# A change to a kernel

A Trainium2 kernel in raw Bass. Each change is traced through the code before it is run; then its result is given, and at the end why.

## The inputs

From the reference program:

~~~python
kernel_name = 'mk_gnn_resnorm_d4_gnn_r64_650d6b'
~~~

The reference program's inputs, by name, type and shape:

~~~text
x: float32 [100000, 48]
src: int32 [25000]
dst: int32 [25000]
edge_attr_40: float32 [25000, 40]
edge_type_8: int32 [25000]
edge_weight: float32 [25000]
edge_weight1: float32 [25000, 1]
node_type_119: int32 [100000]
node_vec: float32 [100000]
L0_gnn_W1: float32 [48, 40]
L0_gnn_b1: float32 [48]
L0_gnn_W2: float32 [48, 48]
L0_gnn_b2: float32 [48]
L0_gnn_emb: float32 [119, 32]
L0_gnn_adaptW: float32 [32, 32]
L0_gnn_gamma: float32 [48]
L0_gnn_beta: float32 [48]
L1_gnn_lap_coefs: float32 [11]
L1_gnn_mf_weights: float32 [1, 11, 1]
L2_gnn_W: float32 [48, 48]
L2_gnn_b: float32 [48]
L3_gnn_weight1: float32 [8, 48, 48]
L3_gnn_weight2: float32 [8, 48, 48]
L3_gnn_bias1: float32 [48]
L3_gnn_bias2: float32 [48]
~~~

## The kernel

This version passes the check below. Parts that the changes do not touch are left out, as marked.

~~~python
from contextlib import ExitStack
import numpy as np
import concourse.bass as bass
from concourse import mybir
from concourse.alu_op_type import AluOpType as ALU
ACT = mybir.ActivationFunctionType
AX = mybir.AxisListType
F32 = mybir.dt.float32
I32 = mybir.dt.int32
I16 = mybir.dt.int16
BF16 = mybir.dt.bfloat16
RMAX = bass.bass_isa.ReduceOp.max
P = 128
N = 100000
E = 25000
D = 48
# ... lines 17 to 21 left out
CUTOFF = 6.0
EPS = 1e-5
# ... lines 24 to 26 left out
NF = NP // P
# ... lines 28 to 39 left out
CH = 56
NC = NF // CH
PI = float(np.pi)
REFINED = 3
assert NP == P * NF and NF % (2 * CH) == 0 and SINK + GE <= NP
# ... lines 45 to 64 left out
def program(nc, a, out):
    with ExitStack() as ctx:
        def sb(name, shape, dt=F32):
            return ctx.enter_context(nc.sbuf_tensor(name, shape, dt))
# ... lines 69 to 77 left out
        agg0_t = table("agg0_t", NP, AW)
        pow_t = table("pow_t", 4 * NP, D)
        y_t = table("y_t", NP, D)
        agg2_t = table("agg2_t", NP, D)
        agg3_t = table("agg3_t", NP, D)
        x2_t = table("x2_t", NP, D)
        x3_t = table("x3_t", NP, D)
        edge_t = table("edge_t", EP + 1, 4)
        x1_t = pow_t[0:NP, :]
        ident = sb("ident", [P, P])
        iota_lo = sb("iota_lo", [P, LO], I16)
        earlier = sb("earlier", [P, 2, GE])
        zeros = sb("zeros", [P, FILL])
        bias3 = sb("bias3", [P, FILL])
        sink = sb("sink", [P, TB])
        src_i = sb("src_i", [P, T + TB], I32)
        dst_i = sb("dst_i", [P, T + TB], I32)
        src_f = sb("src_f", [P, T])
        dst_f = sb("dst_f", [P, T])
        kind_s = sb("kind_s", [P, T])
        srows = sb("srows", [P, T, 2])
        dist = sb("dist", [P, T])
        cutw = sb("cutw", [P, T])
        norm = sb("norm", [P, T])
        w1t = sb("w1t", [R, D])
        b1c = sb("b1c", [D, 1])
        w2b = sb("w2b", [D + 1, D])
        embt = sb("embt", [G, NEL])
        adwt = sb("adwt", [G, G])
        vmat = sb("vmat", [G, NEL])
        kindm = sb("kindm", [NEL, NEL])
# ... lines 109 to 114 stand in the diff
        wl2 = sb("wl2", [2 * D + 1, 2 * D])
        wr1 = sb("wr1", [D, NREL * D])
        br1 = sb("br1", [P, 3])
        wr2 = sb("wr2", [P, 3 * D])
        relc = sb("relc", [P, 3])
        b3b = sb("b3b", [P, D])
        s_ix = sem("indices_loaded")
        s_w = sem("weights_loaded")
        s_c = sem("constants_made")
        s_z = sem("zeros_made")
        s_agg0 = sem("agg0_cleared")
        s_pow = sem("power_tables_cleared")
        s_y = sem("filter_table_cleared")
        s_agg3 = sem("agg3_cleared")
        def piece(eng, tbl, tile, i, width, done):
            flat = tbl.rearrange("a b -> (a b)").rearrange("(p c) -> p c", p=P)
            eng.dma_start(flat[:, bass.ds(i * width, width)], tile[:, 0:width]).then_inc(done, 16)
        def pieces(tbl, width):
            assert tbl.shape[0] * tbl.shape[1] % (P * width) == 0 and width <= FILL
            return tbl.shape[0] * tbl.shape[1] // (P * width)
        WEIGHTS = [(w1t, "w1t"), (b1c, "b1"), (w2b, "w2b"), (embt, "embt"), (adwt, "adwt"),
                   (gammab, "gamma"), (betab, "beta"), (jac, "jacobi"), (coef[:, 0, :], "lap"),
                   (coef[:, 1, :], "mf"), (wl2, "wl2"), (wr1, "wr1"), (br1, "br1"),
                   (wr2, "wr2"), (relc, "relc"), (b3b, "b3"), (dist, "dist"), (norm, "norm")]
        BROADCAST = ("gamma", "beta", "jacobi", "lap", "mf", "b3")
        SR = 20
        with ExitStack() as ph, nc.Block() as block:
            def tmp(name, shape, dt=F32):
                return ph.enter_context(nc.sbuf_tensor(name, shape, dt))
            digit = tmp("digit", [P, 4, T], I32)
            digit_f = tmp("digit_f", [P, 4, T])
# ... lines 146 to 163 left out
            s_sq = sem("outdegree_root")
# ... lines 165 to 171 left out
            def _(sp):
# ... lines 173 to 182 left out
                for tbl, width, done in early:
                    for i in range(pieces(tbl, width)):
                        if k * T // total > 0:
                            sp.wait_ge(s_hot, k * T // total)
                        piece(sp, tbl, zeros, i, width, done)
# ... lines 188 to 191 left out
                sp.dma_start(indeg_t.rearrange("(h l) c -> h (l c)", h=HI), indeg[:, :]).then_inc(s_st, 16)
                sp.wait_ge(s_st, 32)
            @block.gpsimd
            def _(pool):
                pool.iota(iota_lo[:, :], pattern=[[1, LO]], base=0, channel_multiplier=0).then_inc(s_c, 1)
                pool.memset(ident[:, :], 0.0).then_inc(s_c, 1)
                pool.memset(earlier[:, :, :], 1.0).then_inc(s_c, 1)
                pool.iota(sink[:, :], pattern=[[0, TB // 2], [P, 2]], base=SINK, channel_multiplier=1,
                          allow_small_or_imprecise_dtypes=True).then_inc(s_c, 1)
                pool.wait_ge(s_c, 4)
                pool.affine_select(out=ident[:, :], in_=ident[:, :], compare_op=ALU.not_equal, fill=1.0,
                                   base=0, pattern=[[-1, P]], channel_multiplier=1).then_inc(s_c, 1)
                for u in range(2):
                    pool.affine_select(out=earlier[:, u, :], in_=earlier[:, u, :], compare_op=ALU.is_gt,
                                       fill=0.0, base=u * P, pattern=[[-1, GE]],
                                       channel_multiplier=1).then_inc(s_c, 1)
                with pool.Fori(0, T // (2 * SR)) as i:
                    for h in range(2):
                        pool.wait_ge(s_kst, i * 2 + h + 1)
                        pool.nop(nofuse=True)
                        for u in range(SR):
                            pool.indirect_dma_start(
                                out=ring[:, h, u:u + 1], out_offset=None, in_=a["kind"],
                                in_offset=bass.IndirectOffsetOnAxis(ap=stage[:, h, u:u + 1], axis=0),
                            ).then_inc(s_kg[h], 16)
            @block.vector
            def _(dve):
                n = [0]
                def link(ins):
                    n[0] += 1
# ... lines 222 to 227 stand in the diff
                    link(dve.tensor_scalar(digit[:, j, :], ids[:, 0:T], 10, None, ALU.logical_shift_right))
                    link(dve.tensor_scalar(digit[:, j + 1, :], ids[:, 0:T], LO - 1, None, ALU.bitwise_and))
                link(dve.tensor_copy(digit_f[:, :, :], digit[:, :, :]))
                link(dve.tensor_copy(src_f[:, :], src_i[:, 0:T]))
                link(dve.tensor_copy(dst_f[:, :], dst_i[:, 0:T]))
                dve.wait_ge(s_c, 7)
                dve.sem_inc(s_hotu, TB)
                with dve.Fori(0, NB) as i:
                    for u in range(TB):
                        for j in range(2):
                            if j == 0:
                                dve.wait_ge(s_hotu, i * TB + u + 1)
                            dve.tensor_scalar(hot_hi[:, u, j, :], iota_lo[:, 0:HI],
                                              digit_f[:, 2 * j, bass.ds(i * TB + u, 1)], None, ALU.is_equal)
                            ins = dve.tensor_scalar(hot_lo[:, u, j, :], iota_lo[:, :],
                                                    digit_f[:, 2 * j + 1, bass.ds(i * TB + u, 1)], None,
                                                    ALU.is_equal)
                        ins.then_inc(s_hot, 1)
                dve.wait_ge(s_w, 16 * len(WEIGHTS))
                link(dve.tensor_scalar(cutw[:, :], dist[:, :], CUTOFF, None, ALU.min))
                dve.sem_inc(s_cut, 1)
                dve.wait_ge(s_cut, 2)
                link(dve.tensor_scalar(cutw[:, :], cutw[:, :], 1.0, 0.5, ALU.add, ALU.mult))
                link(dve.tensor_scalar(dist[:, :], dist[:, :], CUTOFF, None, ALU.is_lt))
                link(dve.tensor_tensor(cutw[:, :], cutw[:, :], dist[:, :], ALU.mult))
                dve.wait_ge(s_m, 1)
                dve.tensor_copy(vmat[:, :], mat_p[0:G, 0:NEL]).then_inc(s_mc, 1)
                dve.wait_ge(s_m, 2)
                link(dve.tensor_copy(kindm[:, :], mat2_p[0:NEL, 0:NEL]))
                dve.wait_ge(s_coef, 1)
# ... lines 258 to 271 left out
                dve.sem_inc(s_sq, 1)
# ... lines 273 to 277 left out
                dve.wait_ge(s_sq, 2)
            @block.scalar
            def _(act):
# ... lines 281 to 297 left out
                act.activation(cutw[:, :], cutw[:, :], ACT.Sin, bias=halfpi[:, 0:1],
                               scale=-PI / CUTOFF).then_inc(s_cut, 1)
                act.activation(coef[:, 2, :], coef[:, 0, :], ACT.Tanh).then_inc(s_coef, 1)
                act.wait_ge(s_sq, 1)
                act.activation(srow[:, :, 1:2].rearrange("h l c -> h (l c)"), outdeg[:, :],
                               ACT.Sqrt).then_inc(s_sq, 1)
                act.wait_ge(s_sq, 2)
# ... lines 305 to 326 left out
        def later(i):
            return not isinstance(i, int) or i > 0
# ... lines 329 to 378 left out
        with ExitStack() as ph, nc.Block() as block:
# ... lines 380 to 444 left out
            def _(pool):
                pool.iota(iota_f[:, :], pattern=[[1, NEL]], base=0, channel_multiplier=0,
# ... lines 447 to 450 left out
            def _(act):
                def front(j):
# ... lines 453 to 455 left out
                    act.activation(hid[0:D, :], hid_p[0:D, :], ACT.Silu, bias=b1c[:, 0:1]).then_inc(s_hid, 1)
# ... lines 457 to 530 left out
            def _(dve):
# ... lines 532 to 544 left out
                def matrices(qj, s):
# ... lines 546 to 552 left out
                    for u in range(TB):
                        ins = dve.scalar_tensor_tensor(out=junk[:, u, :], in0=keys[:, s, u // 2, :],
                                                       scalar=src_f[:, bass.ds(j * TB + u, 1)],
                                                       in1=earlier[:, u % 2, :], op0=ALU.is_equal, op1=ALU.mult,
                                                       accum_out=rank[:, u:u + 1])
# ... lines 558 to 565 left out
                def step(q, s):
# ... lines 567 to 575 left out
                    for u in range(TB):
                        ins = dve.scalar_tensor_tensor(out=junk2[:, u, :], in0=iota_f[:, :],
                                                       scalar=kind_d[:, u:u + 1], in1=logit_p[:, s, u, 0:NEL],
                                                       op0=ALU.is_equal, op1=ALU.mult,
                                                       accum_out=logit[:, u:u + 1])
# ... lines 581 to 611 left out
        indeg_n = sb("indeg_n", [P, NF])
        cj_n = sb("cj_n", [P, NF])
        dinv_n = sb("dinv_n", [P, NF])
        none_n = sb("none_n", [P, NF])
        s_ld = [sem(f"nodes_loaded{s}") for s in range(2)]
        def loaded(dense, i):
            return i * 32 + (dense * (16 * NC) + 32)
        def nodes(tbl, c, width):
            return tbl.rearrange("(p f) d -> p (f d)", p=P)[:, bass.ds(c * (CH * width), CH * width)]
        def stream(sp, loads, stores, s_res, s_st):
            def load(c, s, tbl, width, tile):
                sp.dma_start(tile[:, s, :, :].rearrange("p f d -> p (f d)"),
                             nodes(tbl, c, width)).then_inc(s_ld[s], 16)
            def store(c, s):
                sp.wait_ge(s_res, c + 1)
                for tbl, width, tile in stores:
                    sp.dma_start(nodes(tbl, c, width),
                                 tile[:, s, :, :].rearrange("p f d -> p (f d)")).then_inc(s_st[s], 16)
            def step(q, s):
                c = q * 2 + s
                for tbl, width, tile, s_used, late in loads:
                    if late and not later(c) or isinstance(c, int) and c + 2 - late >= NC:
                        continue
                    sp.wait_ge(s_used, c + (1 - late))
                    load(c + (2 - late), (s + late) % 2, tbl, width, tile)
                if later(c):
                    store(c - 1, 1 - s)
            for c in range(2):
                for tbl, width, tile, _, _ in loads:
                    load(c, c, tbl, width, tile)
            chunks(sp, step)
            store(NC - 1, 1)
            for s in range(2):
                sp.wait_ge(s_st[s], 16 * len(stores) * (NC // 2))
        class Norm:
            s_cent = sem("norm_centred")
            s_sq = sem("norm_squared")
# ... lines 649 to 658 stand in the diff
                if k == 0:
                    return c * 2 + self.base if later(c) else self.base + 1
                return c * 2 + (self.base + (2 if isinstance(c, int) and c == NC - 1 else 3))
            def centre(self, dve, c, s, did, need, k):
                need(did(dve.tensor_reduce(self.stat[:, s, 0, :], self.x[:, s, :, :], AX.X, ALU.add)))
                need(did(dve.tensor_scalar(self.stat[:, s, 0, :], self.stat[:, s, 0, :], -1.0 / D, None,
                                           ALU.mult)))
                dve.tensor_tensor(self.x[:, s, :, :], self.x[:, s, :, :],
                                  self.stat[:, s, 0, :].unsqueeze(2).to_broadcast([P, CH, D]),
                                  ALU.add).then_inc(self.s_cent, 1)
            def variance(self, dve, c, s, did, need, k):
                dve.wait_ge(self.s_sq, self.count(c, k))
                need(did(dve.tensor_reduce(self.stat[:, s, 1, :], self.sq[:, s, :, :], AX.X, ALU.add)))
                dve.tensor_scalar(self.stat[:, s, 1, :], self.stat[:, s, 1, :], 1.0 / D, EPS, ALU.mult,
                                  ALU.add).then_inc(self.s_var, 1)
            def scale(self, dve, c, s, did, need, k, out):
                dve.wait_ge(self.s_root, self.count(c, k))
                need(did(dve.reciprocal(self.stat[:, s, 2, :], self.stat[:, s, 2, :])))
                return dve.tensor_tensor(out[:, s, :, :], self.x[:, s, :, :],
                                         self.stat[:, s, 2, :].unsqueeze(2).to_broadcast([P, CH, D]), ALU.mult)
# ... lines 679 to 686 stand in the diff
            step(0, 1)
            first = n[0] if n else 0
            with eng.Fori(1, NC // 2 - 1) as q:
                if n:
                    n[1] = (q - 1) * n[2]
                step(q, 0)
                step(q, 1)
            if n:
                assert n[0] == first + n[2], n[0] - first
                n[:2] = [first, (NC // 2 - 2) * n[2]]
            step(NC // 2 - 1, 0)
            step(NC // 2 - 1, 1)
        def chain_of(dve, s_v, n):
            def did(ins):
                n[0] += 1
                ins.then_inc(s_v, 1)
                return n[0]
            def need(k):
                dve.wait_ge(s_v, n[1] + k)
            return did, need
        with ExitStack() as ph, nc.Block() as block:
            def tmp(name, shape, dt=F32):
                return ph.enter_context(nc.sbuf_tensor(name, shape, dt))
            xin = tmp("d0_x", [P, 2, CH, XW])
            agg = tmp("d0_agg", [P, 2, CH, AW])
            x = tmp("d0_sum", [P, 2, CH, D])
            sq = tmp("d0_sq", [P, 2, CH, D])
# ... lines 714 to 720 stand in the diff
            s_sc = sem("d0_scaled")
            s_aff = sem("d0_gamma_beta")
            s_res = sem("d0_result")
            s_v = sem("d0_chain")
            s_n = sem("node_degrees")
            s_nr = sem("node_roots")
            s_stage = sem("source_index_staged")
            s_got = [sem(f"source_rows_got{h}") for h in range(2)]
            s_kept = sem("source_rows_kept")
            @block.sync
            def _(sp):
                sp.dma_start(indeg_n[:, :], indeg_t.rearrange("(p f) c -> p (f c)", p=P)).then_inc(s_n, 16)
                stream(sp, [(agg0_t, AW, agg, s_aggu, 0), (xz_t.bitcast(F32), XW, xin, s_used, 1)],
                       [(x1_t, D, sq)], s_res, s_st)
            @block.gpsimd
            def _(pool):
                def keep(h, at):
                    pool.nop(nofuse=True)
                    pool.tensor_copy(srows[:, :, :].rearrange("p t c -> p (t c)")[:, at],
                                     ring[:, h, :, :].rearrange("p t c -> p (t c)")).then_inc(s_kept, 1)
                def gather(h, at):
                    pool.nop(nofuse=True)
                    pool.tensor_copy(stage[:, h, :], src_i[:, at]).then_inc(s_stage, 1)
                def fetch(h):
                    pool.nop(nofuse=True)
                    for u in range(SR):
                        pool.indirect_dma_start(
                            out=ring[:, h, u, :], out_offset=None, in_=srow_t,
                            in_offset=bass.IndirectOffsetOnAxis(ap=stage[:, h, u:u + 1], axis=0),
                        ).then_inc(s_got[h], 16)
# ... lines 751 to 766 left out
            def _(act):
                act.wait_ge(s_nr, 1)
                act.activation(cj_n[:, :], cj_n[:, :], ACT.Sqrt).then_inc(s_nr, 1)
                def step(q, s):
                    c = q * 2 + s
                    ln.square(act, c, s, 0)
                    if later(c):
                        ln.square(act, c - 1, 1 - s, 1)
                    ln.root(act, c, s, 0)
                    if later(c):
                        ln.root(act, c - 1, 1 - s, 1)
                    act.wait_ge(s_sc, c + 1)
                    for d in range(D):
                        ins = act.activation(x[:, s, :, d], x[:, s, :, d], ACT.Identity,
                                             bias=betab[:, d:d + 1], scale=gammab[:, d:d + 1])
                    ins.then_inc(s_aff, 1)
                chunks(act, step)
                ln.square(act, NC - 1, 1, 1)
                ln.root(act, NC - 1, 1, 1)
            @block.vector
            def _(dve):
                n = [0, 0, 2 * 13]
                did, need = chain_of(dve, s_v, n)
                def again(c, s):
# ... lines 791 to 793 left out
                    ln.centre(dve, c, s, did, need, 1)
                def finish(c, s):
                    ln.scale(dve, c, s, did, need, 1, sq).then_inc(s_res, 1)
                def step(q, s):
# ... lines 798 to 801 left out
                    need(did(dve.tensor_scalar(stat[:, s, 0, :], agg[:, s, :, D], 1e-8, None, ALU.max)))
                    need(did(dve.reciprocal(stat[:, s, 1, :], stat[:, s, 0, :])))
                    need(did(dve.tensor_tensor(x[:, s, :, :], agg[:, s, :, 0:D],
                                               stat[:, s, 1, :].unsqueeze(2).to_broadcast([P, CH, D]),
# ... lines 806 to 810 left out
                    ln.centre(dve, c, s, did, need, 0)
                    if later(c):
                        again(c - 1, 1 - s)
                    ln.variance(dve, c, s, did, need, 0)
                    if later(c):
                        ln.variance(dve, c - 1, 1 - s, did, need, 1)
                    ln.scale(dve, c, s, did, need, 0, x).then_inc(s_sc, 1)
# ... lines 818 to 827 left out
                again(NC - 1, 1)
                ln.variance(dve, NC - 1, 1, did, need, 1)
                finish(NC - 1, 1)
                dve.wait_ge(s_kept, T // SR)
        with ExitStack() as ph, nc.Block() as block:
# ... lines 833 to 853 left out
            count = tmp("count", [P, 1])
# ... lines 855 to 916 left out
            s_root = sem("p_first_weights")
            H2 = 2
            class Levels:
                def __init__(self, eng, tag):
                    self.eng = eng
                    self.reg = {x: eng.alloc_register(f"{tag}_{x}") for x in ("n", "c", "m", "b")}
                    eng.wait_ge(s_nx, 1)
                    for x, v in (("c", 0), ("b", 0)):
                        eng.reg_mov(self.reg[x], v)
                    self.first = self.sizes()
# ... lines 927 to 947 left out
            def _(pool):
                pool.iota(ebase[:, :], pattern=[[0, 1]], base=TOP - EP, channel_multiplier=T,
                          allow_small_or_imprecise_dtypes=True).then_inc(s_lv, 1)
                pool.iota(edge[:, :, 3:4].rearrange("p t c -> p (t c)"), pattern=[[1, T]], base=0,
# ... lines 952 to 967 left out
                def add(tbl, idx, rows, done, u):
                    pool.indirect_dma_start(
                        out=tbl, out_offset=bass.IndirectOffsetOnAxis(ap=idx[:, u:u + 1], axis=0),
                        in_=rows[:, u, :], in_offset=None, compute_op=ALU.add).then_inc(done, 16)
# ... lines 972 to 976 left out
                def power(k, refine):
# ... lines 978 to 984 left out
                    with pool.Fori(0, n) as i:
# ... lines 986 to 990 left out
                        for g in range(2):
# ... lines 992 to 994 left out
                            for tbl, idx, rows, done, ready, sent in (
# ... lines 996 to 1000 left out
                                pool.wait_ge(done, (c + i) * 64 + 32 * g)
                                pool.nop(nofuse=True)
                                for u in (2 * g, 2 * g + 1):
                                    add(tbl, idx, rows, done, u)
# ... lines 1005 to 1037 left out
            def _(act):
# ... lines 1039 to 1047 left out
                act.wait_ge(s_root, 1)
                act.activation(w_k[:, :], w_k[:, :], ACT.Sqrt).then_inc(s_root, 1)
                def power(k, refine):
# ... lines 1051 to 1056 left out
                    with act.Fori(0, n) as i:
# ... lines 1058 to 1069 left out
                        act.activation(rows_y[:, :, :], sum_p[:, :, 0:D], ACT.Copy,
                                       scale=qcur[:, 0:1]).then_inc(s_ry, 1)
# ... lines 1072 to 1091 left out
            def _(pe):
                pe.wait_ge(s_cnt, 1)
                pe.transpose(cnt_p[0:1, 0:P], count[:, 0:1], ident[:, :]).then_inc(s_cntt, 1)
                lv = Levels(pe, "pe")
                def power(k, refine):
# ... lines 1097 to 1109 left out
                    if refine:
                        pe.wait_ge(s_cnt, k + 2)
                        pe.nop(nofuse=True)
                        pe.transpose(cnt_p[0:1, 0:P], count[:, 0:1], ident[:, :]).then_inc(s_cntt, 1)
# ... lines 1114 to 1120 left out
            def _(dve):
# ... lines 1122 to 1132 left out
                def size_and_sort(k):
                    chain(dve.tensor_scalar(live[:, 0:T], key[:, :], 0.5, None, ALU.is_gt))
                    dve.tensor_reduce(count[:, :], live[:, 0:T], AX.X, ALU.add).then_inc(s_cnt, 1)
# ... lines 1136 to 1197 left out
                dve.reciprocal(w_k[:, :], lst[:, :, 2]).then_inc(s_root, 1)
                dve.wait_ge(s_root, 2)
                def power(k, refine):
# ... lines 1201 to 1211 left out
                    with dve.Fori(0, n) as i:
# ... lines 1213 to 1221 left out
                        for u in range(TB):
                            kg = keys[:, 2 * (u // 2):2 * (u // 2) + 2, :].rearrange("p a b -> p (a b)")
                            ins = dve.scalar_tensor_tensor(out=junk[:, u, :], in0=kg, scalar=dkey[:, u:u + 1],
                                                           in1=earlier[:, u % 2, :], op0=ALU.is_equal,
                                                           op1=ALU.mult, accum_out=rank[:, u:u + 1])
# ... lines 1227 to 1253 left out
                    if refine:
                        with dve.Fori(0, n) as i:
                            resume()
                            for h in range(2):
                                dve.wait_ge(s_fg[h], (c + i) * (16 * H2) + 16 * H2)
                                for u in range(H2):
                                    ins = dve.tensor_scalar(fjunk[:, h, u, :], fring[:, h, u, :], 0.0, 0.0,
                                                            ALU.is_equal, ALU.add, accum_out=fcount[:, h, u:u + 1])
                                chain(ins)
                                dve.sem_inc(s_ff, 1)
                                chain(dve.tensor_copy(zero_in[:, bass.ds(i * TB + h * H2, H2)], fcount[:, h, :]))
                            settle()
                        resume()
                        chain(dve.scalar_tensor_tensor(out=key[:, :], in0=zero_in[:, 0:T], scalar=D - 0.5,
                                                       in1=ttop[:, 0:T], op0=ALU.is_lt, op1=ALU.mult))
                        dve.nop(nofuse=True)
                        chain(dve.tensor_scalar(sizes_f[:, 2:3], sizes_f[:, 0:1],
                                                level[0:1, bass.ds(k + 2 * K, 1)], 1.0, ALU.mult, ALU.max))
                        size_and_sort(k + 1)
                        build(lv.sizes(), c + n)
                        chain(dve.reciprocal(w_k[:, :], lst[:, :, 2]))
                        settle()
                with dve.Fori(0, REFINED) as k:
                    power(k, True)
                with dve.Fori(REFINED, K) as k:
                    power(k, False)
        with ExitStack() as ph, nc.Block() as block:
            def tmp(name, shape, dt=F32):
                return ph.enter_context(nc.sbuf_tensor(name, shape, dt))
            xin = tmp("d1_x", [P, 2, CH, D])
            yin = tmp("d1_y", [P, 2, CH, D])
            x = tmp("d1_sum", [P, 2, CH, D])
# ... lines 1286 to 1292 stand in the diff
            s_v = sem("d1_chain")
            @block.sync
            def _(sp):
                stream(sp, [(x1_t, D, xin, s_used, 0), (y_t, D, yin, s_used, 0)], [(x2_t, D, sq), (agg2_t, D, own)],
                       s_res, s_st)
            @block.scalar
# ... lines 1299 to 1312 stand in the diff
                    dve.tensor_tensor(
                        own[:, s, :, :], sq[:, s, :, :],
                        none_n[:, bass.ds((q * 2 + s) * CH, CH)].unsqueeze(2).to_broadcast([P, CH, D]),
                        ALU.mult).then_inc(s_res, 1)
                def step(q, s):
                    c = q * 2 + s
                    if later(q):
                        dve.wait_ge(s_res, c - 1)
                    dve.wait_ge(s_ld[s], loaded(1, q))
                    need(did(dve.tensor_tensor(
                        yin[:, s, :, :], yin[:, s, :, :],
                        dinv_n[:, bass.ds(c * CH, CH)].unsqueeze(2).to_broadcast([P, CH, D]), ALU.mult)))
                    need(did(dve.scalar_tensor_tensor(
                        out=x[:, s, :, :].rearrange("p f d -> p (f d)"),
# ... lines 1327 to 1341 stand in the diff
            def tmp(name, shape, dt=F32):
                return ph.enter_context(nc.sbuf_tensor(name, shape, dt))
            keys = tmp("e2_keys", [P, 2, TB // 2, GE], I32)
            same = tmp("e2_same", [P, 2, TB, GE])
            junk = tmp("e2_junk", [P, TB, GE])
            rank = tmp("e2_rank", [P, TB])
            sidx = tmp("e2_sidx", [P, 2, TB], I32)
            gidx = tmp("e2_gidx", [P, 2, TB], I32)
            xg = tmp("e2_xg", [P, 2, TB, D])
            msg = tmp("e2_msg", [P, TB, D])
            rows = tmp("e2_rows", [P, 2, TB, D])
            sum_p = ph.enter_context(nc.psum_tensor("e2_sum", [P, TB, 128], F32))
            s_key = [sem(f"e2_keys_loaded{s}") for s in range(2)]
            s_gx = [sem(f"e2_rows_got{s}") for s in range(2)]
            s_gi = sem("e2_gather_index")
            s_same = sem("e2_same")
            s_si = sem("e2_scatter_index")
            s_msg = sem("e2_messages")
            s_sum = sem("e2_sums")
            s_rows = sem("e2_rows_ready")
            s_add = [sem(f"e2_added{s}") for s in range(2)]
            s_v = sem("e2_chain")
            @block.sync
            def _(sp):
                sp.sem_inc(s_same, 1)
                def turn(q):
                    for s in range(2):
                        i = q * 2 + s
                        sp.wait_ge(s_same, i)
                        sp.dma_start(keys[:, s, :, :].rearrange("p a b -> p (a b)"),
                                     a["dst_rows"][bass.ds(i, 1), :].partition_broadcast(P)).then_inc(s_key[s], 16)
# ... lines 1373 to 1414 left out
            def _(dve):
# ... lines 1416 to 1421 left out
                def matrices(qj, s):
# ... lines 1423 to 1429 left out
                    for u in range(TB):
                        ins = dve.scalar_tensor_tensor(out=junk[:, u, :], in0=keys[:, s, u // 2, :],
                                                       scalar=dst_f[:, bass.ds(j * TB + u, 1)],
                                                       in1=earlier[:, u % 2, :], op0=ALU.is_equal, op1=ALU.mult,
                                                       accum_out=rank[:, u:u + 1])
# ... lines 1435 to 1451 left out
                            srows[:, bass.ds(i * TB + u, 1), 1:2].rearrange("p a b -> p (a b)"), None, ALU.mult)
                    chain(ins)
                    dve.sem_inc(s_msg, 1)
                    if exists(i + 1):
                        matrices(q + s, 1 - s)
                matrices(0, 0)
                step(0, 0)
                step(0, 1)
                first = n[0]
                with dve.Fori(1, NB // 2 - 2) as q:
                    n[:] = [first, (q - 1) * (2 * STEPS)]
                    step(q, 0)
                    step(q, 1)
                    assert n[0] == first + 2 * STEPS
                n[:] = [first, (NB // 2 - 3) * (2 * STEPS)]
                for i in range(NB - 4, NB):
                    step(i // 2, i % 2)
                for s in range(2):
                    dve.wait_ge(s_add[s], NB // 2 * 64)
        with ExitStack() as ph, nc.Block() as block:
            def tmp(name, shape, dt=F32):
                return ph.enter_context(nc.sbuf_tensor(name, shape, dt))
            def ptmp(name, shape, dt=F32):
                return ph.enter_context(nc.psum_tensor(name, shape, dt))
            NG = CH // 8
            xin = tmp("d2_x", [P, 2, CH, D])
            agg = tmp("d2_agg", [P, 2, CH, D])
            x = tmp("d2_sum", [P, 2, CH, D])
            sq = tmp("d2_sq", [P, 2, CH, D])
            stat = tmp("d2_stat", [P, 2, 3, CH])
# ... lines 1482 to 1488 stand in the diff
            s_v = sem("d2_chain")
            s_h = sem("d2_h")
            s_ht = sem("d2_turned")
            s_hc = sem("d2_turned_copied")
            s_hw = sem("d2_product")
            s_hr = sem("d2_product_used")
            @block.sync
            def _(sp):
                stream(sp, [(x2_t, D, xin, s_used, 0), (agg2_t, D, agg, s_used, 0)], [(x3_t, D, sq)], s_res, s_st)
            @block.tensor
            def _(pe):
                def turn(c, s, g):
                    if g == 0:
                        pe.wait_ge(s_h, c + 2)
                    if g > 0 or later(c):
                        pe.wait_ge(s_hc, c * NG + g)
                    pe.nop(nofuse=True)
                    for j in range(4):
                        pair = agg[:, s, 8 * g + 2 * j:8 * g + 2 * j + 2, :].rearrange("p f d -> p (f d)")
                        ins = pe.transpose(ht_p[0:2 * D, j * P:(j + 1) * P], pair, ident[:, :])
                    ins.then_inc(s_ht, 1)
                def product(c, s, g):
                    pe.wait_ge(s_hc, c * NG + (g + 1))
                    if later(c):
                        pe.wait_ge(s_hr, c * NG + (g + 1 - NG))
                    pe.nop(nofuse=True)
                    for j in range(4):
                        ins = pe.matmul(hw_p[:, g, 2 * D * j:2 * D * (j + 1)], ht[:, (s + g) % 2, j * P:(j + 1) * P],
                                        wl2[:, :], start=True, stop=True)
                    ins.then_inc(s_hw, 1)
# ... lines 1519 to 1528 left out
            def _(act):
                def step(q, s):
                    c = q * 2 + s
                    for g in range(NG):
# ... lines 1533 to 1536 left out
                        if g == 4 and later(c):
                            ln.square(act, c - 1, 1 - s, 0)
                            ln.root(act, c - 1, 1 - s, 0)
                chunks(act, step)
                ln.square(act, NC - 1, 1, 0)
                ln.root(act, NC - 1, 1, 0)
            @block.vector
            def _(dve):
                n = [0, 0, 2 * 4]
                did, need = chain_of(dve, s_v, n)
                def scaled(q, s):
                    dve.wait_ge(s_ld[s], loaded(2, q))
                    dve.tensor_tensor(
                        agg[:, s, :, :], agg[:, s, :, :],
                        cj_n[:, bass.ds((q * 2 + s) * CH, CH)].unsqueeze(2).to_broadcast([P, CH, D]),
                        ALU.mult).then_inc(s_h, 1)
                def step(q, s):
                    c = q * 2 + s
                    if not isinstance(c, int) or c + 1 < NC:
# ... lines 1556 to 1571 left out
                    ln.centre(dve, c, s, did, need, 0)
                    ln.variance(dve, c, s, did, need, 0)
                    ln.scale(dve, c, s, did, need, 0, sq).then_inc(s_res, 1)
# ... lines 1575 to 1577 left out
        with ExitStack() as ph, nc.Block() as block:
# ... lines 1579 to 1635 left out
            def _(act):
# ... lines 1637 to 1642 left out
                def hidden(j):
                    for b in range(NJ):
                        act.wait_ge(s_hp, j * NJ + (b + 1))
                        act.wait_ge(s_hm, j + 1)
                        act.activation(hr[:, b, :], h_p[:, b, :], ACT.Relu, bias=br1[:, b:b + 1]).then_inc(s_hr, 1)
# ... lines 1648 to 1767 left out
                        masks(q + s, 1 - s)
                        index(q + s, 1 - s)
                    dve.wait_ge(s_sum, i + 2)
                    if later(q):
                        dve.wait_ge(s_add[s], q * 64)
                    dve.tensor_reduce(rows[:, s, :, :],
                                      sum_p[:, :, 0:3 * D].rearrange("p t (k d) -> p t d k", k=3), AX.X,
                                      ALU.add).then_inc(s_rows, 1)
                dve.sem_inc(s_msg, 1)
                dve.sem_inc(s_rows, 1)
                matrices(0, 0)
                masks(0, 0)
                index(0, 0)
                step(0, 0)
                step(0, 1)
                first = n[0]
                with dve.Fori(1, NB // 2 - 2) as q:
                    n[:] = [first, (q - 1) * (2 * STEPS)]
                    step(q, 0)
                    step(q, 1)
                    assert n[0] == first + 2 * STEPS
                n[:] = [first, (NB // 2 - 3) * (2 * STEPS)]
                for i in range(NB - 4, NB):
                    step(i // 2, i % 2)
                for s in range(2):
                    dve.wait_ge(s_add[s], NB // 2 * 64)
        with ExitStack() as ph, nc.Block() as block:
            def tmp(name, shape, dt=F32):
                return ph.enter_context(nc.sbuf_tensor(name, shape, dt))
            xin = tmp("d3_x", [P, 2, CH, D])
            agg = tmp("d3_agg", [P, 2, CH, D])
# ... lines 1799 to 1805 stand in the diff
            s_v = sem("d3_chain")
            @block.sync
            def _(sp):
                stream(sp, [(x3_t, D, xin, s_used, 0), (agg3_t, D, agg, s_used, 0)], [(out, D, sq)], s_res, s_st)
            @block.scalar
# ... lines 1811 to 1824 stand in the diff
                def step(q, s):
                    c = q * 2 + s
                    if later(q):
                        dve.wait_ge(s_res, c - 1)
                    dve.wait_ge(s_ld[s], loaded(3, q))
                    need(did(dve.scalar_tensor_tensor(
                        out=x[:, s, :, :].rearrange("p f d -> p (f d)"),
# ... lines 1832 to 1846 stand in the diff
def arrange(inputs):
    get = {k: np.asarray(v) for k, v in inputs.items()}
    f32, i32 = np.float32, np.int32
    xz = np.zeros((NP, XW), i32)
    xz[:N, 0:D] = get["x"].view(i32)
    xz[:N, D] = get["node_vec"].view(i32)
    xz[:N, D + 1] = get["node_type_119"]
    kind = np.zeros(NP, i32)
    kind[:N] = get["node_type_119"]
    def edges(v, fill=0):
        full = np.zeros((EP,) + v.shape[1:], v.dtype)
        full[:E] = v
        if len(v.shape) == 1 and fill:
            full[E:] = fill
        return full.reshape((P, T) + v.shape[1:])
    def columns(v):
        return np.concatenate([v, np.zeros((P, TB), v.dtype)], 1)
    def by_step(v):
        return np.ascontiguousarray(v.T).reshape(NB, TB * P)
    src = edges(get["src"].astype(i32), SPARE_SRC)
    dst = edges(get["dst"].astype(i32), SPARE_DST)
    ea = edges(get["edge_attr_40"])
    rel = edges(get["edge_type_8"].astype(i32))
    w2 = get["L2_gnn_W"]
    wl2 = np.zeros((2 * D + 1, 2 * D), f32)
    wl2[:D, :D] = w2.T
    wl2[D:2 * D, D:] = w2.T
    wl2[2 * D] = np.tile(get["L2_gnn_b"], 2)
    wr1, wr2, br1 = get["L3_gnn_weight1"], get["L3_gnn_weight2"], get["L3_gnn_bias1"]
    return {
        "xz": xz, "kind": kind[:, None],
# ... lines 1878 to 1907 left out
~~~

## The check

Each version is built for the chip and then run in the instruction-level simulator with its race detector on. The run must end, and the outputs must be finite and agree with the reference within bounds. A version can fail by a data race, a semaphore race, a deadlock, NaN or inf, wrong values, a read of memory that it has not written, or a refusal by the build. The simulator fills memory that was never written with NaN and refuses most reads of bytes that still belong to an earlier tile. The race detector takes semaphore waits and drains, with what follows from them, as order. Queue order serves between TensorE's matmuls and transposes, except in the row-tile case below; on another engine it does not order a compute instruction's write after an earlier compute instruction's read, whatever the distance. It also counts as data races, when nothing orders them, two engines on one PSUM bank and 32-partition quadrant, reads included; two matmuls from different row tiles of one tiling mode into one bank and quadrant; and two Pool instructions in which different Q7 cores both read or both write the same 16 partitions, the cores being counted from each operand's start partition. A wait on an engine's compute instruction covers its earlier compute instructions. Most reads of SBUF or PSUM bytes last written under another tensor's name are refused, padding included.

## Change 1, to the kernel above

~~~diff
--- before.py
+++ after.py
@@ -109,6 +109,7 @@
         gammab = sb("gammab", [P, D])
         betab = sb("betab", [P, D])
         halfpi = sb("halfpi", [P, 1])
+        eps = sb("eps", [P, 1])
         jac = sb("jac", [P, (K + 1) * (K + 1)])
         coef = sb("coef", [P, 6, K + 1])
         qk = sb("qk", [P, K + 2])
@@ -222,6 +223,7 @@
                     ins.then_inc(s_dig, 1)
                     dve.wait_ge(s_dig, n[0])
                 dve.memset(zeros[:, :], 0.0).then_inc(s_z, 1)
+                dve.memset(eps[:, :], EPS)
                 dve.memset(halfpi[:, :], PI / 2).then_inc(s_z, 1)
                 dve.wait_ge(s_ix, 32)
                 for j, ids in ((0, src_i), (2, dst_i)):
@@ -649,10 +651,12 @@
             s_var = sem("norm_variance")
             s_root = sem("norm_root")
             done = 0
-            def __init__(self, x, sq, stat, per_chunk):
+            var_done = 0
+            def __init__(self, x, sq, stat, per_chunk, vectors):
                 self.x, self.sq, self.stat, self.per = x, sq, stat, per_chunk
-                self.base = Norm.done
+                self.base, self.var_base = Norm.done, Norm.var_done
                 Norm.done += per_chunk * NC
+                Norm.var_done += vectors * NC
             def count(self, c, k):
                 if self.per == 1:
                     return c + (self.base + 1)
@@ -679,8 +683,17 @@
             def square(self, act, c, s, k):
                 act.wait_ge(self.s_cent, self.count(c, k))
                 act.activation(self.sq[:, s, :, :], self.x[:, s, :, :], ACT.Square).then_inc(self.s_sq, 1)
+            def square_sums(self, act, c, s, k):
+                act.wait_ge(self.s_cent, self.count(c, k))
+                for f in range(CH):
+                    ins = act.activation(self.sq[:, s, f, :], self.x[:, s, f, :], ACT.Square,
+                                         accum_out=self.stat[:, s, 1, f:f + 1])
+                ins.then_inc(self.s_sq, 1)
+                act.wait_ge(self.s_sq, self.count(c, k))
+                act.activation(self.stat[:, s, 2, :], self.stat[:, s, 1, :], ACT.Sqrt, bias=eps[:, 0:1],
+                               scale=1.0 / D).then_inc(self.s_root, 1)
             def root(self, act, c, s, k):
-                act.wait_ge(self.s_var, self.count(c, k))
+                act.wait_ge(self.s_var, self.count(c, k) + (self.var_base - self.base))
                 act.activation(self.stat[:, s, 2, :], self.stat[:, s, 1, :], ACT.Sqrt).then_inc(self.s_root, 1)
         def chunks(eng, step, n=None):
             step(0, 0)
@@ -714,7 +727,7 @@
             stat = tmp("d0_stat", [P, 2, 3, CH])
             stage = tmp("sr_stage", [P, 2, SR], I32)
             ring = tmp("sr_ring", [P, 2, SR, 2])
-            ln = Norm(x, sq, stat, 2)
+            ln = Norm(x, sq, stat, 2, 2)
             s_st = [sem(f"d0_stored{s}") for s in range(2)]
             s_used = sem("d0_features_used")
             s_aggu = sem("d0_sums_used")
@@ -1286,7 +1299,7 @@
             own = tmp("d1_own", [P, 2, CH, D])
             sq = tmp("d1_sq", [P, 2, CH, D])
             stat = tmp("d1_stat", [P, 2, 3, CH])
-            ln = Norm(x, sq, stat, 1)
+            ln = Norm(x, sq, stat, 1, 0)
             s_st = [sem(f"d1_stored{s}") for s in range(2)]
             s_used = sem("d1_inputs_used")
             s_res = sem("d1_result")
@@ -1299,14 +1312,11 @@
             def _(act):
                 def step(q, s):
                     c = q * 2 + s
-                    if later(c):
-                        ln.root(act, c - 1, 1 - s, 0)
-                    ln.square(act, c, s, 0)
+                    ln.square_sums(act, c, s, 0)
                 chunks(act, step)
-                ln.root(act, NC - 1, 1, 0)
             @block.vector
             def _(dve):
-                n = [0, 0, 2 * 7]
+                n = [0, 0, 2 * 6]
                 did, need = chain_of(dve, s_v, n)
                 def finish(q, s):
                     need(did(ln.scale(dve, q * 2 + s, s, did, need, 0, sq)))
@@ -1327,15 +1337,12 @@
                         in0=xin[:, s, :, :].rearrange("p f d -> p (f d)"), scalar=qk[:, K + 1:K + 2],
                         in1=yin[:, s, :, :].rearrange("p f d -> p (f d)"), op0=ALU.mult, op1=ALU.add)))
                     dve.sem_inc(s_used, 1)
-                    if later(c):
-                        ln.variance(dve, c - 1, 1 - s, did, need, 0)
                     if later(q):
                         dve.wait_ge(s_st[s], q * 32)
                     ln.centre(dve, c, s, did, need, 0)
                     if later(c):
                         finish(q - 1 + s, 1 - s)
                 chunks(dve, step, n)
-                ln.variance(dve, NC - 1, 1, did, need, 0)
                 finish(NC // 2 - 1, 1)
         own_rows = sb("own_rows", [P, T], I32)
         with ExitStack() as ph, nc.Block() as block:
@@ -1482,7 +1489,7 @@
             ht = tmp("d2_turned", [2 * D + 1, 2, 4 * P])
             ht_p = ptmp("d2_turned_p", [P, 512])
             hw_p = ptmp("d2_product", [P, NG, 512])
-            ln = Norm(x, sq, stat, 1)
+            ln = Norm(x, sq, stat, 1, 1)
             s_st = [sem(f"d2_stored{s}") for s in range(2)]
             s_used = sem("d2_inputs_used")
             s_res = sem("d2_result")
@@ -1799,7 +1806,7 @@
             x = tmp("d3_sum", [P, 2, CH, D])
             sq = tmp("d3_sq", [P, 2, CH, D])
             stat = tmp("d3_stat", [P, 2, 3, CH])
-            ln = Norm(x, sq, stat, 1)
+            ln = Norm(x, sq, stat, 1, 0)
             s_st = [sem(f"d3_stored{s}") for s in range(2)]
             s_used = sem("d3_inputs_used")
             s_res = sem("d3_result")
@@ -1811,14 +1818,11 @@
             def _(act):
                 def step(q, s):
                     c = q * 2 + s
-                    if later(c):
-                        ln.root(act, c - 1, 1 - s, 0)
-                    ln.square(act, c, s, 0)
+                    ln.square_sums(act, c, s, 0)
                 chunks(act, step)
-                ln.root(act, NC - 1, 1, 0)
             @block.vector
             def _(dve):
-                n = [0, 0, 2 * 5]
+                n = [0, 0, 2 * 4]
                 did, need = chain_of(dve, s_v, n)
                 def finish(c, s):
                     ln.scale(dve, c, s, did, need, 0, sq).then_inc(s_res, 1)
@@ -1832,15 +1836,12 @@
                         in0=agg[:, s, :, :].rearrange("p f d -> p (f d)"), scalar=0.0,
                         in1=xin[:, s, :, :].rearrange("p f d -> p (f d)"), op0=ALU.max, op1=ALU.add)))
                     dve.sem_inc(s_used, 1)
-                    if later(c):
-                        ln.variance(dve, c - 1, 1 - s, did, need, 0)
                     if later(q):
                         dve.wait_ge(s_st[s], q * 16)
                     ln.centre(dve, c, s, did, need, 0)
                     if later(c):
                         finish(c - 1, 1 - s)
                 chunks(dve, step, n)
-                ln.variance(dve, NC - 1, 1, did, need, 0)
                 finish(NC - 1, 1)
 def power_table(k):
     return 0 if k == 0 else 3 if k == 1 else 1 + k % 2
~~~

### Trace

1. The hunks, in order.
- `eps = sb("eps", [P, 1])`: one persistent 4-byte column per partition, placed before `jac`.
- `dve.memset(eps[:, :], EPS)`: no increment, placed between the two memsets that raise `s_z`.
- `Norm.__init__` gains `vectors`, `var_done` and `var_base`.
- `square_sums`: 56 ACT squares with `accum_out` into `stat[:, s, 1, f]`, one `s_sq` increment, a wait on `s_sq`, then a Sqrt into `stat[:, s, 2, :]` that raises `s_root`. `root` shifts its `s_var` target.
- d0 becomes `Norm(..., 2, 2)`, d1 `(1, 0)`, d2 `(1, 1)`, d3 `(1, 0)`.
- d1 and d3, ACT: the step becomes `square_sums`, and the trailing `root` goes.
- d1 and d3, DVE: `variance` goes, and the `n[2]` values become 2*6 and 2*4.

2. The `eps` bytes. Is the write ordered before ACT reads it as a bias? The memset has no increment. The first reader is the Sqrt in d1, behind `act.wait_ge(self.s_cent, ...)`. That increment comes from the DVE centring `tensor_tensor`, far later on the queue that did the memset, and a wait on an engine's compute instruction covers its earlier compute ones. `s_z` still receives one increment from each of its two memsets, so its waiters see the same values. The halfpi increment now simply covers one more memset. `eps` is not passed through `link`, so `s_dig` and `n[0]` do not move. The methods use the lower-case `eps` as a closure of `program`, which is assigned well before they are called. Growth is tiny, so no space sum is needed.

3. `s_var` bases. The `var_base` values are d0 = 0, d1 = 2NC, d2 = 2NC and d3 = 3NC. The `base` values are 0, 2NC, 3NC and 4NC.
- In d0 the correction is 0, and `variance` runs twice per chunk (k = 0 and k = 1), so `s_var` ends at 2NC.
- d1 adds nothing.
- In d2, `root` for chunk 0 waits for 0 + 3NC + 1 + (2NC - 3NC) = 2NC + 1, which is what the first d2 `variance` raises. The last chunk waits for NC - 1 + 2NC + 1 = 3NC, the last increment.
- d3 never waits on `s_var`.

Could a missed increment leave d2 hanging? It could not: d2's DVE still prints one `ln.variance(dve, c, s, did, need, 0)` per step.

4. `s_sq`, `s_root` and `s_cent`. Each still rises once per chunk in d1, d2 and d3. In d1, chunk 0: centre raises `s_cent` to 2NC + 1, the 56th square raises `s_sq` to 2NC + 1, the ACT wait is for 2NC + 1, and the Sqrt raises `s_root` to 2NC + 1. A middle chunk c uses c + 2NC + 1 throughout, and the last uses 3NC. Then d2 starts at base 3NC, so its `variance` wait on `s_sq` at 3NC + 1 is not met early by d1's increments. ACT's activations are the only incrementers of `s_sq` and `s_root`, and DVE's centring `tensor_tensor` is the only one of `s_cent`, so no wait can be met by different increments.

5. RAW inside `square_sums`. The Sqrt reads 56 accumulator columns, while only the last square carries the increment. The Trainium skill's Vector page warns that a ScalarE accumulator output used by the next op as its `scale` operand is read stale without a semaphore. Here `act.wait_ge(self.s_sq, self.count(c, k))` stands between, and the wait on the 56th square covers the other 55. The destinations are distinct columns, so no two accumulator writes overlap.

6. Legality and value.
- Input and output are `[P, 48]` and the accumulator is `[P, 1]` fp32 in SBUF. The skill's ScalarE table page has the accumulator add results along the free dim, so column f receives the sum of 48 squares of row f.
- The Sqrt has a pointer bias and an immediate scale, the same form as the Sin call with `halfpi`. It computes sqrt(sum/48 + EPS), the value the removed DVE `tensor_scalar` plus the old Sqrt gave.
- Does one accumulation leak into the next instruction, or need a seeded column? The skill does not spell out the reset between instructions. The per-instruction `accum_out` in the kernel's DVE code expects a fresh sum, but that is another engine. A small doubt remains.

7. WAR on `stat[:, s, 1, :]`. ACT's Sqrt(c) reads it and ACT's squares(c+2) write it, and queue order does not order a write after a read there. Path: Sqrt(c) raises `s_root`. DVE `finish` for c, in step c+1, waits for that count. DVE step c+2 then runs centre, raising `s_cent`. ACT waits for it before its first square. For c = 0 this is root 2NC + 1, then finish(0) in step 1, then centre(2) raising `s_cent` to 2NC + 3, the value squares(2) need. That path closes it.

8. WAR on `stat[:, s, 2, :]`. The scale `tensor_tensor` of chunk c reads it, and Sqrt(c+2) writes it after `s_cent` of centre(c+2), a later DVE instruction. Covered.

9. What the removed `variance` carried on DVE. It waited `s_sq`, which proved that centre(c) and the square had completed.
- `stat[:, s, 0, :]` is rewritten by centre(c+2) after centre(c)'s `tensor_tensor` read it. finish(c) waits `s_root`, which ACT raises only after its wait on `s_cent` of chunk c, so the read is complete.
- `x[:, s]` is rewritten in step c+2. ACT's reads end before `s_root` of c. DVE's scale read ends under `need(did(...))` in d1, and in d3 under `dve.wait_ge(s_res, c - 1)`.
- The RAW from the in-place centring into scale's read of `x` takes the same `s_root` path.

10. `sq` and `own`.
- Scale writes `sq[:, s]` after all 56 squares wrote it; the `s_root` wait covers them.
- Squares(c+2) overwrite what the store of c reads. DVE waits `s_st[s]` at q * 32 (d1) or q * 16 (d3) before `ln.centre`, and ACT sits behind `s_cent`. At q = 1 in d1 both stores of slot s have given 32.
- d1's `own` multiply reads `sq[:, s]` earlier on DVE than centre(c+2), so that increment covers it.

11. Chain counts.
- d1 full step: the `yin` multiply 1, the sum 1, centre 2, the reciprocal in scale 1, the outer `did` on scale 1. That is 6, and two steps give 12.
- d3: the sum 1, centre 2, reciprocal 1, so 4 per step and 8 for two.

The assertion `n[0] == first + n[2]` holds for both. Steps (0, 0) and (0, 1) have fewer, which `first` absorbs. After the loop `n[1] = (NC // 2 - 2) * n[2]` matches the trips q = 1..NC/2 - 2.

12. Progress. ACT step c needs only centre(c). DVE step c does centre(c) and then finish(c-1), which needs ACT step c-1, itself needing only centre(c-1). The tail `finish` needs the Sqrt of NC - 1, which ACT now issues in its last step, so dropping the trailing `ln.root` leaves no waiter stranded. No cycle.

13. Forecast. No fault was found. The riskiest new access is the ACT accumulator write into `stat[:, s, 1, f]` two chunks after the Sqrt read it. It is closed by DVE's `dve.wait_ge(self.s_root, ...)` in `scale`, followed by centre's `s_cent` increment and ACT's wait. What remains is the `accum_out` detail of step 6. A pass is expected.

Verdict before the run: it passes the check (chance of passing: 89 in 100).

### Result

The version passed the check.

## Why change 1 passed

A near version deadlocked:

~~~text
DeadlockException: Deadlock detected!
simulate(): machine quiescent with 16 timeline(s) still parked — deadlock:
  core 0 I-6364: parked on SemWait { wait: SyncWait { sync_type: semaphore, id: 220, ant_name: Some("d2_inputs_used"), wait_mode: sem_ge_imm, wait_value: Some(2), wait_reg: None }, receive_overhead_ns: 0 }
  core 0 I-6593: parked on SemWait { wait: SyncWait { sync_type: semaphore, id: 225, ant_name: Some("d2_turned_copied"), wait_mode: sem_ge_imm, wait_value: Some(13), wait_reg: None }, receive_overhead_ns: 12 }
[cut]
~~~

From that version to this one:

~~~diff
--- before.py
+++ after.py
@@ -652,8 +652,10 @@
             s_root = sem("norm_root")
             done = 0
-            def __init__(self, x, sq, stat, per_chunk):
+            var_done = 0
+            def __init__(self, x, sq, stat, per_chunk, vectors):
                 self.x, self.sq, self.stat, self.per = x, sq, stat, per_chunk
-                self.base = Norm.done
+                self.base, self.var_base = Norm.done, Norm.var_done
                 Norm.done += per_chunk * NC
+                Norm.var_done += vectors * NC
             def count(self, c, k):
                 if self.per == 1:
@@ -692,5 +694,5 @@
                                scale=1.0 / D).then_inc(self.s_root, 1)
             def root(self, act, c, s, k):
-                act.wait_ge(self.s_var, self.count(c, k))
+                act.wait_ge(self.s_var, self.count(c, k) + (self.var_base - self.base))
                 act.activation(self.stat[:, s, 2, :], self.stat[:, s, 1, :], ACT.Sqrt).then_inc(self.s_root, 1)
         def chunks(eng, step, n=None):
@@ -726,5 +728,5 @@
             stage = tmp("sr_stage", [P, 2, SR], I32)
             ring = tmp("sr_ring", [P, 2, SR, 2])
-            ln = Norm(x, sq, stat, 2)
+            ln = Norm(x, sq, stat, 2, 2)
             s_st = [sem(f"d0_stored{s}") for s in range(2)]
             s_used = sem("d0_features_used")
@@ -1298,5 +1300,5 @@
             sq = tmp("d1_sq", [P, 2, CH, D])
             stat = tmp("d1_stat", [P, 2, 3, CH])
-            ln = Norm(x, sq, stat, 1)
+            ln = Norm(x, sq, stat, 1, 0)
             s_st = [sem(f"d1_stored{s}") for s in range(2)]
             s_used = sem("d1_inputs_used")
@@ -1488,5 +1490,5 @@
             ht_p = ptmp("d2_turned_p", [P, 512])
             hw_p = ptmp("d2_product", [P, NG, 512])
-            ln = Norm(x, sq, stat, 1)
+            ln = Norm(x, sq, stat, 1, 1)
             s_st = [sem(f"d2_stored{s}") for s in range(2)]
             s_used = sem("d2_inputs_used")
@@ -1805,5 +1807,5 @@
             sq = tmp("d3_sq", [P, 2, CH, D])
             stat = tmp("d3_stat", [P, 2, 3, CH])
-            ln = Norm(x, sq, stat, 1)
+            ln = Norm(x, sq, stat, 1, 0)
             s_st = [sem(f"d3_stored{s}") for s in range(2)]
             s_used = sem("d3_inputs_used")
~~~

The change stops d1 and d3 from raising `s_var`, while `root` in d2 still waits on it. The counter therefore no longer keeps pace with `s_sq` and `s_root`. After d0 it stands at 2NC, and d1 adds nothing. In d2, `self.count(0, 0)` is 3NC + 1, because `base` is 3NC. The line that keeps it right is `self.count(c, k) + (self.var_base - self.base)`. With `var_base` = 2NC the target becomes 2NC + 1, which is the first d2 `variance`. The last target is 3NC, the last increment.

The near version waited for 3NC + 1, but d2 can raise `s_var` only to 3NC even if every chunk ran. ACT therefore parks in `ln.root(act, c - 1, 1 - s, 0)` at chunk 1, where `g == 4`.

The message fits. With NG = 7, `d2_turned_copied` >= 13 belongs to chunk 1: 7 + 6 for a `turn`, or 7 + 5 + 1 for a `product`. `d2_inputs_used` >= 2 is likely the load queue's `s_used` wait, and DVE is likely held in `scale` by the missing `s_root`. The uncut message lines name neither ACT's wait nor `s_var`, so that link is derived from the code. The deciding rule is that a `wait_ge` on a counter that only rises never passes if its target is above the value to which the increments that can still be issued can raise it.

The trace in hindsight. The forecast was right. Step 3 decided it, computing the d2 targets 2NC + 1 and 3NC against the increments.

Step 11 is false in "Steps (0, 0) and (0, 1) have fewer": `later(1)` is true, so step (0, 1) runs `finish` and has the full 6 links in d1 and 4 in d3. Only (0, 0) is short, with 4 and 3, so `first` is 10 and 7. The assertion still holds.

Step 6 left open whether each `accum_out` starts fresh. The pass settles that for the simulator only; on the chip it is not run. No step rested on a left-out line for its verdict.

To carry over. When a semaphore shared by successive phases loses its increments in some phases, recompute the wait base of every later phase from that semaphore's own increments, apart from counters that still advance everywhere.
